# A change to a kernel

A Trainium2 kernel in raw Bass. Each change is traced through the code before it is run; then its result is given, and at the end why.

## The inputs

The reference program's inputs, by name, type and shape:

~~~text
x: float32 [6250, 64]
src: int32 [206250]
dst: int32 [206250]
edge_attr_64: float32 [206250, 64]
L0_gnn_u: float32 [16, 32]
L0_gnn_W1: float32 [128, 128]
L0_gnn_b1: float32 [128]
L0_gnn_W2: float32 [128, 128]
L0_gnn_b2: float32 [128]
L0_gnn_Wa: float32 [128, 224]
L0_gnn_ba: float32 [128]
L0_gnn_Wb: float32 [64, 128]
L0_gnn_bb: float32 [64]
~~~

## The kernel

This version passes the check below. Lines that stand in the diff are not repeated here, as marked.

~~~python
import concourse.bass as bass
from concourse import mybir
from contextlib import ExitStack
N, E, D, H, DU = 6250, 206250, 64, 128, 32
P = 128
TILE = 128
TPG = 4
GE = TILE * TPG
UNROLL = 8
STEPS = -(-E // (GE * UNROLL))
NG = -(-E // GE)
# ... lines 12 to 18 stand in the diff
NCH = RB // RCH
HALVES = [(0, 7), (7, NCH)]
C = H + 1
# ... lines 22 to 30 stand in the diff
    ACT = mybir.ActivationFunctionType
    AX = mybir.AxisListType
    ds = bass.ds
    table = nc.dram_tensor("p_table", (NROWS, H), f32, kind="Internal").ap()
    sums = nc.dram_tensor("sums", (NSETS * NROWS, C), f32, kind="Internal").ap()
    ctx = ExitStack()
    with ctx:
        def sb(name, shape, dt):
            return ctx.enter_context(nc.sbuf_tensor(name, shape, dt))
        def sem(name):
            return ctx.enter_context(nc.semaphore(name))
# ... lines 42 to 56 stand in the diff
        o2 = o1 + 4 * TPG * C
        X = regA[:, o2:o2 + GRING * TPG * H].rearrange("p (s t f) -> p s t f", s=GRING, f=H)
# ... lines 59 to 73 stand in the diff
        h2 = sb("h2", [P, 2, TPG, C], f32)
        cnt = sb("cnt", [P, UNROLL, TPG], f32)
        extra = sb("extra", [P, 2, TPG], f32)
        idx = sb("idx", [P, UNROLL, TPG], i32)
        gidx = sb("gidx", [P, GRING, TPG], i32)
        zeros = sb("zeros", [P, C * 10], f32)
        ident = sb("ident", [P, P], f32)
# ... lines 81 to 96 stand in the diff
        u0 = sb("u0", [DU, 1], f32)
        b1b = sb("b1b", [P, H], f32)
        b2b = sb("b2b", [P, H], f32)
        b2w = sb("b2w", [P, 2, H], f32)
        b2p = sb("b2p", [P, 3, H], bf16)
        b2R = sb("b2R", [P, TPG, H], bf16)
        bac = sb("bac", [H, 1], f32)
        biasz = sb("biasz", [H, 1], f32)
        bbb = sb("bbb", [P, D], f32)
        stat = sb("stat", [P, 5, RB], f32)
        viol = sb("viol", [P, 6], f32)
        mode = sb("mode", [1, 1], i32)
        rc = sb("rc", [P, 2, RCH], f32)
# ... lines 110 to 116 stand in the diff
        bank = ctx.enter_context(nc.psum_tensor("bank", [P, 8, 512], f32))
        psDst, psSrc = bank[:, 0, :], bank[:, 1, :]
        def psL1(s):
            return bank[:, 2 + s, :]
        def psL2(s):
            return bank[:, 4 + s, :]
        psSum = bank[:, 6:8, 0:2 * C]
        x_in = [sem(f"x_in{n}") for n in range(2)]
        src_rows_in = sem("src_rows_in")
        dst_rows_in = sem("dst_rows_in")
        src_cols_in = sem("src_cols_in")
        dst_cols_in = sem("dst_cols_in")
        base_in = sem("base_in")
        w1_in = sem("w1_in")
        w2_in = sem("w2_in")
        b2_in = sem("b2_in")
        wz_in = sem("wz_in")
        consts = sem("consts")
        zeroed = sem("zeroed")
        sums_zeroed = sem("sums_zeroed")
        dve_step = sem("dve_step")
        act_step = sem("act_step")
        ln_centred = sem("ln_centred")
        ln_squared = sem("ln_squared")
        ln_var = sem("ln_var")
        ln_std = sem("ln_std")
        h_ready = sem("h_ready")
        hT_psum = sem("hT_psum")
        hT_ready = sem("hT_ready")
        p_psum = sem("p_psum")
        p_ready = sem("p_ready")
        table_stored = sem("table_stored")
        far_ready = sem("far_ready")
# ... lines 150 to 156 stand in the diff
        home_ready = sem("home_ready")
        sel_ready = sem("sel_ready")
        b2_ready = sem("b2_ready")
        xbb_ready = sem("xbb_ready")
        zb_psum = sem("zb_psum")
        biasz_ready = sem("biasz_ready")
        ea_in = [sem(f"ea_in{q}") for q in range(4)]
        win_in = [sem(f"win_in{q}") for q in range(UNROLL)]
        bcast_done = sem("bcast_done")
        oh_ready = sem("oh_ready")
        mask_ready = sem("mask_ready")
        extra_ready = sem("extra_ready")
        idx_ready = sem("idx_ready")
        l1_done = sem("l1_done")
        h1_ready = sem("h1_ready")
        l2_done = sem("l2_done")
        h2_ready = sem("h2_ready")
        sum_done = sem("sum_done")
        scat_ready = sem("scat_ready")
        added = [sem(f"added{k}") for k in range(NSETS)]
        gidx_ready = sem("gidx_ready")
# ... lines 178 to 183 stand in the diff
        z_psum = sem("z_psum")
        z_ready = sem("z_ready")
        o_psum = sem("o_psum")
        o_ready = sem("o_ready")
        stored = sem("stored")
        block = ctx.enter_context(nc.Block())
        def live(i, j):
            return not isinstance(i, int) or 0 <= UNROLL * i + j < NG
        def wait(eng, s, value):
            if not isinstance(value, int) or value > 0:
                eng.wait_ge(s, value)
        def run_steps(eng, step, lead, lag):
            for j in range(-lead, UNROLL):
                step(0, j)
            with eng.Fori(1, STEPS - 1) as i:
                for j in range(UNROLL):
                    step(i, j)
            for j in range(UNROLL + lag):
                step(STEPS - 1, j)
        @block.sync
        def _(sp):
            x_v = x.rearrange("(p r) f -> p r f", p=P)
# ... lines 206 to 224 stand in the diff
            def step(i, j):
                if not live(i, j):
                    return
                g = UNROLL * i + j
                if j % 2 == 0:
                    wait(sp, l1_done, g - UNROLL + 2)
                    sp.dma_start(R[0:D, j:j + 2, :], ea[ds(4 * i + j // 2, 1)].rearrange("o f (q e) -> (o f) q e", q=2)).then_inc(ea_in[j // 2], 16)
                wait(sp, l1_done, g - UNROLL + 1)
                wait(sp, table_stored, 32)
                row = sp.value_load(base[0:1, ds(g, 1)], min_val=0, max_val=N - 1)
                sp.dma_start(L[D:P, j, :], table[ds(row, WIN), :]).then_inc(win_in[j], 16)
            run_steps(sp, step, 0, 0)
# ... lines 237 to 249 stand in the diff
            nc.gpsimd.memset(ident[:, :], 0.0).then_inc(consts, 1)
            nc.gpsimd.memset(tri[:, :], 1.0).then_inc(consts, 1)
# ... lines 252 to 279 stand in the diff
            pool.reg_load(nought, zeros[0:1, 0:1].bitcast(i32))
            def step(i, j, general):
                if general and live(i, j + GLEAD):
                    s = (j + GLEAD) % GRING
                    n = UNROLL * i + j + GLEAD
                    wait(pool, gathered[s], 16 * TPG * (UNROLL // GRING * i + (j + GLEAD) // GRING))
                    wait(pool, l1_done, n - GRING + 1)
                    nc.gpsimd.tensor_copy(gidx[:, s, :], dstI[:, ds(TPG * n, TPG)]).then_inc(gidx_ready, 1)
                    pool.wait_ge(gidx_ready, n + 1)
                    pool.reg_add(bound, nought, NROWS - 1)
                    for t in range(TPG):
                        nc.gpsimd.indirect_dma_start(out=X[:, s, t, :], out_offset=None, in_=table,
                                                     in_offset=bass.IndirectOffsetOnAxis(ap=gidx[:, s, t:t + 1], axis=0), bounds_check=bound).then_inc(gathered[s], 16)
                if not live(i, j) or j < 0:
                    return
                g = UNROLL * i + j
                for t in range(TPG):
                    k = (TPG * j + t) % NSETS
                    wait(pool, added[k], 16 * (UNROLL * TPG // NSETS * i + (TPG * j + t) // NSETS))
                    if t == 0:
                        pool.wait_ge(idx_ready, g + 1)
                        pool.wait_ge(scat_ready, g + 1)
                    pool.reg_add(bound, nought, NSETS * NROWS - 1)
                    nc.gpsimd.indirect_dma_start(out=sums, out_offset=bass.IndirectOffsetOnAxis(ap=idx[:, j, t:t + 1], axis=0),
                                                 in_=scat[:, j % 4, t, :], in_offset=None, bounds_check=bound,
                                                 compute_op=ALU.add).then_inc(added[k], 16)
            general = pool.value_load(mode[0:1, 0:1], min_val=0, max_val=1)
            with pool.If(general == 0):
# ... lines 308 to 318 stand in the diff
            with nc.allow_non_contiguous_dma("two columns of a float per partition"):
# ... lines 320 to 356 stand in the diff
            def step(i, j):
                if live(i, j):
                    g = UNROLL * i + j
                    act.wait_ge(l1_done, g + 1)
                    wait(act, l2_done, g - 1)
                    nc.scalar.activation(h1[:, j % 2, :], psL1(j % 2), ACT.Relu).then_inc(h1_ready, 1)
                if live(i, j - 1):
                    g = UNROLL * i + j - 1
                    act.wait_ge(l2_done, g + 1)
                    wait(act, sum_done, g - 1)
                    nc.scalar.activation(h2[:, (j - 1) % 2, :, 0:H], psL2((j - 1) % 2).rearrange("p (t f) -> p t f", t=TPG), ACT.Relu).then_inc(h2_ready, 1)
                if live(i, j - 2):
                    g = UNROLL * i + j - 2
                    act.wait_ge(sum_done, g + 1)
                    for t in range(TPG):
                        n = TPG * (j - 2 - 4) + t
                        wait(act, added[n % NSETS], 16 * (UNROLL * TPG // NSETS * i + n // NSETS + 1))
                    nc.scalar.activation(scat[:, (j - 2) % 4, :, :].rearrange("p (a t) c -> p a (t c)", a=2), psSum, ACT.Copy).then_inc(scat_ready, 1)
            run_steps(act, step, 0, 2)
            for c in range(NCH + 2):
                if c < NCH:
                    act.wait_ge(aggT_psum, c + 1)
                    if c >= 2:
                        act.wait_ge(z_psum, c - 1)
                    nc.scalar.activation(aggT[:, c % 2, :], bank[:, c % 2, :], ACT.Copy).then_inc(aggT_ready, 1)
                if 1 <= c <= NCH:
                    act.wait_ge(z_psum, c)
                    if c >= 3:
                        act.wait_ge(o_psum, c - 2)
                    nc.scalar.activation(zT[:, (c - 1) % 2, :], bank[:, 2 + (c - 1) % 2, :], ACT.Relu, bias=biasz[:, :]).then_inc(z_ready, 1)
        @block.vector
        def _(dve):
            V = nc.vector
            count = [0]
            def link(ins):
                count[0] += 1
                ins.then_inc(dve_step, 1)
                dve.wait_ge(dve_step, count[0])
            half = (WIN - 1) / 2
            V.memset(zeros[:, :], 0.0).then_inc(zeroed, 1)
# ... lines 397 to 403 stand in the diff
                dve.wait_ge(x_in[n], 16)
                link(V.tensor_reduce(stat[:, 0, r0:r1], x_sb[:, r0:r1, :], axis=AX.X, op=ALU.add))
                link(V.tensor_scalar(stat[:, 3, r0:r1], stat[:, 0, r0:r1], 1.0 / D, None, ALU.mult))
                V.tensor_tensor(h_sb[:, r0:r1, :], x_sb[:, r0:r1, :], stat[:, 3, r0:r1].unsqueeze(2).broadcast_to([P, r1 - r0, D]), ALU.subtract).then_inc(ln_centred, 1)
            for n, (c0, c1) in enumerate(HALVES):
# ... lines 409 to 419 stand in the diff
            link(V.tensor_tensor(b2w[:, 1, :], b2w[:, 0, :], b2p[:, 1, :], ALU.subtract))
            link(V.tensor_copy(b2p[:, 2, :], b2w[:, 1, :]))
            link(V.tensor_scalar(b2w[:, 0, :], b2p[:, 0, :], ident[:, 0:1], None, ALU.mult))
# ... lines 423 to 443 stand in the diff
            def step(i, j):
                if live(i, j):
                    g = UNROLL * i + j
                    dve.wait_ge(bcast_done, g + 1)
                    wait(dve, l1_done, g - UNROLL + 1)
                    V.tensor_scalar(R[D:P, j, :], psDst[D:P, :], oh_row[D:P, :], None, ALU.is_equal).then_inc(oh_ready, 1)
                    wait(dve, sum_done, g - 3)
                    for t in range(TPG):
                        mask = V.scalar_tensor_tensor(out=S[:, j % 4, t, :], in0=psSrc[:, t * TILE:(t + 1) * TILE], scalar=srcF[:, ds(TPG * g + t, 1)],
                                                      in1=tri[:, :], op0=ALU.is_equal, op1=ALU.mult, accum_out=cnt[:, j, t:t + 1])
                    mask.then_inc(mask_ready, 1)
                if live(i, j - 1):
                    g = UNROLL * i + j - 1
                    dve.wait_ge(mask_ready, g + 1)
                    wait(dve, idx_ready, g - 1)
                    V.scalar_tensor_tensor(out=extra[:, (j - 1) % 2, :], in0=cnt[:, (j - 1) % UNROLL, :], scalar=1.5, in1=toscrap[:, ds(TPG * g, TPG)],
                                           op0=ALU.is_gt, op1=ALU.mult).then_inc(extra_ready, 1)
                if live(i, j - 2):
                    g = UNROLL * i + j - 2
                    dve.wait_ge(extra_ready, g + 1)
                    wait(dve, scat_ready, g - 3)
# ... lines 465 to 496 stand in the diff
                        if c == c0:
# ... lines 498 to 519 stand in the diff
            pe.wait_ge(biasz_ready, 1)
            pe.wait_ge(p_ready, NCH)
            def step(i, j, general):
                if live(i, j) and j >= 0:
                    g = UNROLL * i + j
                    pe.wait_ge(oh_ready, g + 1)
                    pe.wait_ge(ea_in[j // 2], 16 * (i + 1))
                    pe.wait_ge(win_in[j], 16 * (i + 1))
                    wait(pe, h1_ready, g - 1)
                    if not general:
                        T.matmul(psL1(j % 2), L[:, j, :], R[:, j, :], start=True, stop=True).then_inc(l1_done, 1)
                    else:
                        T.matmul(psL1(j % 2), L[:, j, :], R[:, j, :], start=True, stop=False)
                        pe.wait_ge(gathered[j % GRING], 16 * TPG * (UNROLL // GRING * i + j // GRING + 1))
                        for t in range(TPG):
                            last = T.matmul(psL1(j % 2)[:, t * TILE:(t + 1) * TILE], X[:, j % GRING, t, :], ident[:, :], start=False, stop=t == TPG - 1)
                        last.then_inc(l1_done, 1)
                if live(i, j - 1) and j - 1 >= -1:
                    g = UNROLL * i + j - 1
                    s = (j - 1) % 2
                    pe.wait_ge(h1_ready, g + 1)
                    wait(pe, h2_ready, g - 1)
                    T.matmul(psL2(s), onesb[:, :], b2R[:, :, :].rearrange("p t f -> p (t f)"), start=True, stop=False)
                    for t in range(TPG):
                        last = T.matmul(psL2(s)[:, t * H:(t + 1) * H], h1[:, s, t * TILE:(t + 1) * TILE], w2[:, :], start=False, stop=t == TPG - 1)
                    last.then_inc(l2_done, 1)
                if live(i, j - 2):
                    g = UNROLL * i + j - 2
                    pe.wait_ge(h2_ready, g + 1)
                    pe.wait_ge(mask_ready, g + 1)
                    wait(pe, scat_ready, g)
                    for t in range(TPG):
                        last = T.matmul(bank[:, 6 + t // 2, (t % 2) * C:(t % 2 + 1) * C], S[:, (j - 2) % 4, t, :], h2[:, (j - 2) % 2, t, :], start=True, stop=True)
# ... lines 553 to 565 stand in the diff
            with pe.If(general == 1):
                run_steps(pe, lambda i, j: step(i, j, True), 2, 2)
            pe.wait_ge(scat_ready, NG)
            for c in range(NCH + 2):
                if c < NCH:
                    pe.wait_ge(agg_ready, c + 1)
                    if c >= 2:
                        pe.wait_ge(aggT_ready, c - 1)
                    for r in range(RCH):
                        last = T.transpose(bank[:, c % 2, r * P:(r + 1) * P], agg[:, c % 2, r, :], ident[:, :])
                    last.then_inc(aggT_psum, 1)
                if 1 <= c <= NCH:
                    n = c - 1
# ... lines 579 to 586 stand in the diff
                    if n >= 2:
                        pe.wait_ge(o_ready, n - 1)
                    for r in range(RCH):
                        last = T.matmul(bank[:, 4 + n % 2, r * D:(r + 1) * D], zT[:, n % 2, r * P:(r + 1) * P], wb[:, :], start=True, stop=True)
                    last.then_inc(o_psum, 1)
def kernel(x, src, dst, edge_attr_64, L0_gnn_u, L0_gnn_W1, L0_gnn_b1, L0_gnn_W2, L0_gnn_b2, L0_gnn_Wa, L0_gnn_ba, L0_gnn_Wb, L0_gnn_bb):
    import numpy as np
    import concourse.bacc as bacc
    from concourse.bass_utils import run_bass_kernel_spmd
# ... lines 596 to 610 stand in the diff
        "b1": np.asarray(L0_gnn_b1),
        "w2t": np.ascontiguousarray(np.asarray(L0_gnn_W2).T),
        "b2": np.asarray(L0_gnn_b2),
        "wat": np.ascontiguousarray(np.asarray(L0_gnn_Wa).T),
        "ba": np.asarray(L0_gnn_ba),
        "wbt": np.ascontiguousarray(np.asarray(L0_gnn_Wb).T),
        "bb": np.asarray(L0_gnn_bb),
    }
    nc = bacc.Bacc("TRN2", target_bir_lowering=False, num_devices=1)
    args = {}
    for name, a in arrays.items():
        args[name] = nc.dram_tensor(f"in_{name}", a.shape, mybir.dt.from_np(a.dtype), kind="ExternalInput").ap()
    out = nc.dram_tensor("out", (NROWS, D), mybir.dt.float32, kind="ExternalOutput").ap()
    build(nc, out=out, **args)
    r = run_bass_kernel_spmd(nc, [{f"in_{name}": a for name, a in arrays.items()}], core_ids=[0])
    return r.results[0]["out"][:N]
~~~

## The check

Each version is built for the chip and then run in the instruction-level simulator with its race detector on. The run must end, and the outputs must be finite and agree with the reference within bounds. A version can fail by a data race, a semaphore race, a deadlock, NaN or inf, wrong values, a read of memory that it has not written, or a refusal by the build. The simulator fills memory that was never written with NaN and refuses most reads of bytes that still belong to an earlier tile.

## Change 1, to the kernel above

~~~diff
--- before.py
+++ after.py
@@ -12,7 +12,7 @@
 NT = NG * TPG
 PAIRS = -(-NG // 2)
 WIN = 64
-SELP = 64
+GPP = 4
 RB = -(-N // (P * 4)) * 4
 NROWS = P * RB
 RCH = 4
@@ -22,9 +22,10 @@
 SCRAP = N
 GRING, GLEAD = 4, 3
 NACC = 4
+OLAG = 8
 NSETS = 4
 EPS = 1e-5
-assert STEPS <= SELP and N + P < NROWS and N + WIN <= NROWS
+assert NG <= P * GPP and N + P < NROWS and N + WIN <= NROWS
 def build(nc, x, src_cols, dst_cols, src_rows, dst_rows, ea, u, w1t, b1, w2t, b2, wat, ba, wbt, bb, out):
     f32, bf16, i32 = mybir.dt.float32, mybir.dt.bfloat16, mybir.dt.int32
     ALU = mybir.AluOpType
@@ -42,15 +43,14 @@
         x_sb = sb("x_sb", [P, RB, D], f32)
         h_sb = sb("h_sb", [P, RB, D], f32)
         o_sb = h_sb
-        hT_all = sb("hT", [P, NROWS], f32)
-        hT = hT_all[0:D, :]
-        sq = hT_all[:, NROWS - RB * D:NROWS].rearrange("p (r f) -> p r f", f=D)
-        RW = UNROLL * GE
+        hT = sb("hT", [P, NCH, RCH // 2, P], f32)
+        sq = sb("sq", [P, RB, D], f32)
+        RW = GPP * GE
         KC = RCH * C
         regA = sb("regA", [P, max(2 * RW, 4 * 2 * GE + 4 * TPG * C + GRING * TPG * H)], f32)
         src_ri = regA[:, 0:RW].bitcast(i32).rearrange("p (b e) -> p b e", e=GE)
         src_rf = regA[:, 0:RW].rearrange("p (b e) -> p b e", e=GE)
-        dst_ri = regA[0:SELP, RW:2 * RW].bitcast(i32).rearrange("p (b e) -> p b e", e=GE)
+        dst_ri = regA[:, RW:2 * RW].bitcast(i32).rearrange("p (b e) -> p b e", e=GE)
         R = regA[:, 0:4 * 2 * GE].rearrange("p (q e) -> p q e", q=UNROLL)
         o1 = 4 * 2 * GE
         scat = regA[:, o1:o1 + 4 * TPG * C].rearrange("p (s t c) -> p s t c", s=4, c=C)
@@ -59,15 +59,16 @@
         regB = sb("regB", [P, max(RB * H, NACC * NSETS * KC)], f32)
         p_sb = regB[:, 0:RB * H].rearrange("p (r f) -> p r f", f=H)
         SA = regB[:, 0:NACC * NSETS * KC].rearrange("p (s k c) -> p s k c", s=NACC, k=NSETS)
-        srcR = sb("srcR", [P, UNROLL, GE], bf16)
-        dstR = sb("dstR", [P, UNROLL, GE], bf16)
-        far = hT_all[0:SELP, 0:RW // 2].bitcast(bf16)
+        srcH = sb("srcH", [P, GPP, GE], bf16)
+        srcL = sb("srcL", [P, GPP, GE], bf16)
+        dstR = sb("dstR", [P, GPP, GE], bf16)
+        far = sq.rearrange("p r f -> p (r f)")[:, 0:RW // 2].bitcast(bf16)
         srcI = sb("srcI", [P, NT], i32)
         srcF = sb("srcF", [P, NT], f32)
         home = sb("home", [P, NT], f32)
         toscrap = sb("toscrap", [P, NT], f32)
         dstI = sb("dstI", [P, NT], i32)
-        base = sb("base", [1, SELP * UNROLL], i32)
+        base = sb("base", [1, P * GPP], i32)
         L = sb("L", [P, UNROLL, H], f32)
         S = sb("S", [P, 4, TPG, TILE], f32)
         h1 = sb("h1", [P, 2, GE], f32)
@@ -81,16 +82,16 @@
         tri = sb("tri", [P, P], f32)
         onesf = sb("onesf", [P, P], f32)
         onesb = sb("onesb", [P, P], bf16)
-        sel = sb("sel", [P, SELP], bf16)
+        sel = sb("sel", [P, P], bf16)
         winrow = sb("winrow", [P, 1], f32)
         oh_row = sb("oh_row", [P, 1], f32)
         scrapc = sb("scrapc", [P, 1], f32)
         epsc = sb("epsc", [P, 1], f32)
         midc = sb("midc", [P, 2], f32)
         tabrow = sb("tabrow", [P, TPG], f32)
-        w1x = sb("w1x", [D, H], f32)
+        w1x = sb("w1x", [P, 2, H], f32)
         w2 = sb("w2", [H, H], f32)
-        wax = sb("wax", [D, H], f32)
+        wax = sb("wax", [P, H], f32)
         waa = sb("waa", [H, H], f32)
         wau = sb("wau", [DU, H], f32)
         wb = sb("wb", [H, D], f32)
@@ -110,7 +111,8 @@
         def take(width, at=[0]):
             at[0] += width
             return regA[:, at[0] - width:at[0]]
-        s2, s1 = take(2 * KC), take(KC)
+        s2 = take(2 * 2 * KC).rearrange("p (s k) -> p s k", s=2)
+        s1 = take(KC)
         agg = take(2 * GE).rearrange("p (s r f) -> p s r f", s=2, f=H)
         aggT = take(2 * GE).rearrange("p (s e) -> p s e", s=2)
         zT = take(2 * GE).rearrange("p (s e) -> p s e", s=2)
@@ -150,7 +152,7 @@
         viol_sum = sem("viol_sum")
         mode_ready = sem("mode_ready")
         src_high = sem("src_high")
-        srcR_ready = sem("srcR_ready")
+        srcL_ready = sem("srcL_ready")
         dstR_ready = sem("dstR_ready")
         srcF_ready = sem("srcF_ready")
         toscrap_ready = sem("toscrap_ready")
@@ -178,6 +180,7 @@
         gathered = [sem(f"gathered{s}") for s in range(GRING)]
         acc_in = [sem(f"acc_in{s}") for s in range(NACC)]
         s2_done = sem("s2_done")
+        s1_done = sem("s1_done")
         agg_ready = sem("agg_ready")
         aggT_psum = sem("aggT_psum")
         aggT_ready = sem("aggT_ready")
@@ -206,19 +209,32 @@
             for n, (c0, c1) in enumerate(HALVES):
                 sp.dma_start(x_sb[:, RCH * c0:RCH * c1, :], x_v[:, RCH * c0:RCH * c1, :]).then_inc(x_in[n], 16)
             sp.dma_start(dst_ri, dst_rows).then_inc(dst_rows_in, 16)
-            sp.dma_start(src_ri[0:SELP, :, :], src_rows).then_inc(src_rows_in, 16)
-            sp.dma_start(src_ri[SELP:P, :, :], src_rows).then_inc(src_rows_in, 16)
-            sp.dma_start(w1x[:, :], w1t[0:D, :]).then_inc(w1_in, 16)
+            sp.dma_start(src_ri, src_rows).then_inc(src_rows_in, 16)
+            sp.wait_ge(consts, 11)
+            for q in range(2):
+                sp.dma_start(w1x[q * D:(q + 1) * D, q, :], w1t[0:D, :]).then_inc(w1_in, 16)
             sp.dma_start(b1b[:, :], b1.partition_broadcast(P)).then_inc(w1_in, 16)
             sp.dma_start(L[0:D, :, :], w1t[D:2 * D, :].unsqueeze(1).broadcast_to([D, UNROLL, H])).then_inc(w2_in, 16)
             sp.dma_start(w2[:, :], w2t).then_inc(w2_in, 16)
             with nc.allow_non_contiguous_dma("first dst of each group"):
                 sp.dma_start(base[0:1, :], dst_rows[:, :, 0:1].rearrange("(a s) b o -> a (s b o)", a=1)).then_inc(base_in, 16)
-            table_v = table.rearrange("(p r) f -> p r f", p=P)
-            for c0, c1 in HALVES:
+            def zero(k):
+                sp.dma_start(sums[k * NROWS // 2:(k + 1) * NROWS // 2, :].rearrange("(p a b) c -> p a (b c)", p=P, b=2),
+                             zeros[:, 0:2 * C].unsqueeze(1).broadcast_to([P, RB // 4, 2 * C])).then_inc(sums_zeroed, 16)
+            def store_p(n):
+                c0, c1 = HALVES[n]
                 sp.wait_ge(p_ready, c1)
                 sp.dma_start(table_v[:, RCH * c0:RCH * c1, :], p_sb[:, RCH * c0:RCH * c1, :]).then_inc(table_stored, 16)
-            sp.wait_ge(srcR_ready, 1)
+            table_v = table.rearrange("(p r) f -> p r f", p=P)
+            sp.wait_ge(zeroed, 1)
+            for k in range(5):
+                zero(k)
+            store_p(0)
+            zero(5)
+            store_p(1)
+            zero(6)
+            zero(7)
+            sp.wait_ge(srcL_ready, 1)
             sp.wait_ge(dstR_ready, 1)
             sp.wait_ge(base_in, 16)
             sp.wait_ge(w2_in, 32)
@@ -237,13 +253,15 @@
             for k in range(NSETS):
                 sp.wait_ge(added[k], 16 * -(-(NT - k) // NSETS))
             sums_v = sums.rearrange("(k p r) c -> p k (r c)", k=NSETS, p=P)
-            for c in range(NCH):
-                wait(sp, s2_done, c - NACC + 1)
-                sp.dma_start(SA[:, c % NACC, :, :], sums_v[:, :, c * KC:(c + 1) * KC]).then_inc(acc_in[c % NACC], 16)
             out_v = out.rearrange("(p r) f -> p r f", p=P)
-            for c in range(NCH):
-                sp.wait_ge(o_ready, c + 1)
-                sp.dma_start(out_v[:, RCH * c:RCH * (c + 1), :], o_sb[:, RCH * c:RCH * (c + 1), :]).then_inc(stored, 16)
+            for c in range(NCH + OLAG):
+                if c < NCH:
+                    wait(sp, s2_done, c - NACC + 1)
+                    sp.dma_start(SA[:, c % NACC, :, :], sums_v[:, :, c * KC:(c + 1) * KC]).then_inc(acc_in[c % NACC], 16)
+                if c >= OLAG:
+                    n = c - OLAG
+                    sp.wait_ge(o_ready, n + 1)
+                    sp.dma_start(out_v[:, RCH * n:RCH * (n + 1), :], o_sb[:, RCH * n:RCH * (n + 1), :]).then_inc(stored, 16)
             sp.wait_ge(stored, 16 * NCH)
         @block.gpsimd
         def _(pool):
@@ -252,28 +270,28 @@
             nc.gpsimd.memset(onesf[:, :], 1.0).then_inc(consts, 1)
             nc.gpsimd.memset(onesb[:, :], 1.0).then_inc(consts, 1)
             nc.gpsimd.memset(h2[:, :, :, H:C], 1.0).then_inc(consts, 1)
+            nc.gpsimd.memset(w1x[:, :, :], 0.0).then_inc(consts, 1)
             nc.gpsimd.iota(winrow[:, :], [[0, 1]], base=-D, channel_multiplier=1, allow_small_or_imprecise_dtypes=True).then_inc(consts, 1)
             nc.gpsimd.iota(scrapc[:, :], [[0, 1]], base=SCRAP, channel_multiplier=1, allow_small_or_imprecise_dtypes=True).then_inc(consts, 1)
             nc.gpsimd.iota(tabrow[:, :], [[NROWS, TPG]], base=0, channel_multiplier=0, allow_small_or_imprecise_dtypes=True).then_inc(consts, 1)
-            pool.wait_ge(consts, 8)
+            pool.wait_ge(consts, 9)
             nc.gpsimd.affine_select(out=ident[:, :], in_=ident[:, :], compare_op=ALU.not_equal, fill=1.0, base=0,
                                     pattern=[[-1, P]], channel_multiplier=1).then_inc(consts, 1)
             nc.gpsimd.affine_select(out=tri[:, :], in_=tri[:, :], compare_op=ALU.is_ge, fill=0.0, base=0,
                                     pattern=[[-1, P]], channel_multiplier=1).then_inc(consts, 1)
+            pool.wait_ge(consts, 11)
+            pool.wait_ge(ln_centred, 2)
+            pool.wait_ge(wz_in, 16 * 8)
+            nc.gpsimd.tensor_tensor(x_sb[:, :, :], x_sb[:, :, :], bbb[:, :].unsqueeze(1).broadcast_to([P, RB, D]), ALU.add).then_inc(xbb_ready, 1)
             pool.wait_ge(src_high, 2)
-            pool.wait_ge(consts, 10)
-            nc.gpsimd.tensor_tensor(srcR[SELP:P], src_rf[SELP:P], srcR[SELP:P], ALU.subtract).then_inc(srcR_ready, 1)
+            nc.gpsimd.tensor_tensor(srcL[:, :, :], src_rf, srcH[:, :, :], ALU.subtract).then_inc(srcL_ready, 1)
             pool.wait_ge(srcF_ready, 1)
-            pool.wait_ge(srcR_ready, 1)
             nc.gpsimd.tensor_tensor(home[:, :].rearrange("p (g t) -> p g t", t=TPG), srcF[:, :].rearrange("p (g t) -> p g t", t=TPG),
                                     tabrow[:, :].unsqueeze(1).broadcast_to([P, NG, TPG]), ALU.add).then_inc(home_ready, 1)
-            pool.wait_ge(ln_centred, 2)
-            pool.wait_ge(wz_in, 16 * 7)
-            nc.gpsimd.tensor_tensor(x_sb[:, :, :], x_sb[:, :, :], bbb[:, :].unsqueeze(1).broadcast_to([P, RB, D]), ALU.add).then_inc(xbb_ready, 1)
             pool.wait_ge(mode_ready, 1)
             pool.wait_ge(table_stored, 32)
             pool.wait_ge(dst_cols_in, 16)
-            pool.wait_ge(sums_zeroed, 16 * NSETS)
+            pool.wait_ge(sums_zeroed, 16 * 2 * NSETS)
             nought = pool.alloc_register("nought")
             bound = pool.alloc_register("bound")
             pool.wait_ge(zeroed, 1)
@@ -308,11 +326,17 @@
                 run_steps(pool, lambda i, j: step(i, j, False), 0, 0)
             with pool.If(general == 1):
                 run_steps(pool, lambda i, j: step(i, j, True), GLEAD, 0)
+            for c in range(NCH):
+                s = c % NACC
+                pool.wait_ge(acc_in[s], 16 * (c // NACC + 1))
+                wait(pool, s1_done, c - 1)
+                nc.gpsimd.tensor_tensor(s2[:, c % 2, :], SA[:, s, 0:2, :].rearrange("p k c -> p (k c)"), SA[:, s, 2:4, :].rearrange("p k c -> p (k c)"), ALU.add).then_inc(s2_done, 1)
         @block.scalar
         def _(act):
             act.dma_start(b2b[:, :], b2.partition_broadcast(P)).then_inc(b2_in, 16)
             act.dma_start(srcI[:, :], src_cols).then_inc(src_cols_in, 16)
-            act.dma_start(wax[:, :], wat[0:D, :]).then_inc(wz_in, 16)
+            act.dma_start(wax[0:D, :], wat[0:D, :]).then_inc(wz_in, 16)
+            act.dma_start(wax[D:2 * D, :], wat[0:D, :]).then_inc(wz_in, 16)
             act.dma_start(waa[:, :], wat[D:D + H, :]).then_inc(wz_in, 16)
             act.dma_start(wau[:, :], wat[D + H:D + H + DU, :]).then_inc(wz_in, 16)
             act.dma_start(wb[:, :], wbt).then_inc(wz_in, 16)
@@ -320,37 +344,33 @@
                 act.dma_start(u0[:, :], u[0:1, :].rearrange("a k -> k a")).then_inc(wz_in, 16)
                 act.dma_start(bac[:, :], ba.rearrange("(k a) -> k a", a=1)).then_inc(wz_in, 16)
             act.dma_start(bbb[:, :], bb.partition_broadcast(P)).then_inc(wz_in, 16)
+            act.dma_start(dstI[:, :], dst_cols).then_inc(dst_cols_in, 16)
             act.wait_ge(ln_centred, 1)
             (a0, a1), (a2, a3) = [(RCH * c0, RCH * c1) for c0, c1 in HALVES]
             nc.scalar.activation(sq[:, a0:a1, :], h_sb[:, a0:a1, :], ACT.Square).then_inc(ln_squared, 1)
             act.wait_ge(ln_centred, 2)
             nc.scalar.activation(sq[:, a2:a3, :], h_sb[:, a2:a3, :], ACT.Square).then_inc(ln_squared, 1)
-            act.wait_ge(src_rows_in, 32)
-            nc.scalar.activation(srcR[:, :, :], src_ri, ACT.Copy).then_inc(src_high, 1)
-            act.wait_ge(src_high, 1)
-            nc.scalar.activation(src_rf[SELP:P], src_ri[SELP:P], ACT.Copy).then_inc(src_high, 1)
             act.wait_ge(ln_var, 1)
             nc.scalar.activation(stat[:, 2, a0:a1], stat[:, 1, a0:a1], ACT.Sqrt, bias=epsc[:, :], scale=1.0 / D).then_inc(ln_std, 1)
             act.wait_ge(ln_var, 2)
             nc.scalar.activation(stat[:, 2, a2:a3], stat[:, 1, a2:a3], ACT.Sqrt, bias=epsc[:, :], scale=1.0 / D).then_inc(ln_std, 1)
+            act.wait_ge(src_rows_in, 16)
+            nc.scalar.activation(srcH[:, :, :], src_ri, ACT.Copy).then_inc(src_high, 1)
+            act.wait_ge(src_high, 1)
+            nc.scalar.activation(src_rf, src_ri, ACT.Copy).then_inc(src_high, 1)
+            for c in range(NCH):
+                act.wait_ge(hT_psum, c + 1)
+                nc.scalar.activation(hT[:, c, :, :], bank[:, c % 2, 0:RCH // 2 * P].rearrange("p (q e) -> p q e", e=P), ACT.Copy).then_inc(hT_ready, 1)
             act.wait_ge(dstR_ready, 1)
             act.wait_ge(zeroed, 4)
-            nc.scalar.activation(far, dstR[0:SELP].rearrange("p b e -> p (b e)"), ACT.Abs, bias=midc[0:SELP, 0:1]).then_inc(act_step, 1)
+            nc.scalar.activation(far, dstR[:, :, :].rearrange("p b e -> p (b e)"), ACT.Abs, bias=midc[:, 0:1]).then_inc(act_step, 1)
             act.wait_ge(act_step, 1)
-            nc.scalar.activation(far, far, ACT.Relu, bias=midc[0:SELP, 1:2], accum_out=viol[0:SELP, 1:2]).then_inc(far_ready, 1)
+            nc.scalar.activation(far, far, ACT.Relu, bias=midc[:, 1:2], accum_out=viol[:, 1:2]).then_inc(far_ready, 1)
             act.wait_ge(far_ready, 1)
-            for c in range(NCH):
-                act.wait_ge(hT_psum, c + 1)
-                nc.scalar.activation(hT[:, c * GE:(c + 1) * GE], bank[0:D, c % 2, :], ACT.Copy).then_inc(hT_ready, 1)
-            act.wait_ge(zeroed, 4)
-            act.dma_start(dstI[:, :], dst_cols).then_inc(dst_cols_in, 16)
-            for k in range(NSETS):
-                act.dma_start(sums[k * NROWS:(k + 1) * NROWS, :].rearrange("(p a b) c -> p a (b c)", p=P, b=4),
-                              zeros[:, 0:4 * C].unsqueeze(1).broadcast_to([P, RB // 4, 4 * C])).then_inc(sums_zeroed, 16)
             act.wait_ge(src_cols_in, 16)
             nc.scalar.activation(srcF[:, :], srcI[:, :], ACT.Copy).then_inc(srcF_ready, 1)
             act.wait_ge(srcF_ready, 1)
-            act.wait_ge(consts, 10)
+            act.wait_ge(consts, 11)
             nc.scalar.activation(toscrap[:, :], srcF[:, :], ACT.Identity, bias=scrapc[:, :], scale=-1.0).then_inc(toscrap_ready, 1)
             act.wait_ge(zb_psum, 1)
             nc.scalar.activation(biasz[:, :], bank[:, 6, 0:1], ACT.Identity, bias=bac[:, :]).then_inc(biasz_ready, 1)
@@ -397,7 +417,6 @@
             V.memset(epsc[:, :], EPS).then_inc(zeroed, 1)
             V.memset(midc[:, 0:1], -half)
             V.memset(midc[:, 1:2], -half - 0.5).then_inc(zeroed, 1)
-            V.memset(dstR[SELP:P, :, :], 0.0)
             V.memset(viol[:, :], 0.0).then_inc(zeroed, 1)
             for n, (c0, c1) in enumerate(HALVES):
                 r0, r1 = RCH * c0, RCH * c1
@@ -409,11 +428,17 @@
                 r0, r1 = RCH * c0, RCH * c1
                 dve.wait_ge(ln_squared, n + 1)
                 V.tensor_reduce(stat[:, 1, r0:r1], sq[:, r0:r1, :], axis=AX.X, op=ALU.add).then_inc(ln_var, 1)
+            for n, (c0, c1) in enumerate(HALVES):
+                r0, r1 = RCH * c0, RCH * c1
+                dve.wait_ge(ln_std, n + 1)
+                link(V.reciprocal(stat[:, 4, r0:r1], stat[:, 2, r0:r1]))
+                V.scalar_tensor_tensor(out=h_sb[:, r0:r1, :], in0=h_sb[:, r0:r1, :], scalar=0.0, in1=stat[:, 4, r0:r1].unsqueeze(2).broadcast_to([P, r1 - r0, D]),
+                                       op0=ALU.max, op1=ALU.mult).then_inc(h_ready, 1)
             dve.wait_ge(dst_rows_in, 16)
-            V.tensor_tensor(dstR[0:SELP], dst_ri, dst_ri[:, :, 0:1].broadcast_to([SELP, UNROLL, GE]), ALU.subtract).then_inc(dstR_ready, 1)
-            dve.wait_ge(consts, 10)
+            V.tensor_tensor(dstR[:, :, :], dst_ri, dst_ri[:, :, 0:1].broadcast_to([P, GPP, GE]), ALU.subtract).then_inc(dstR_ready, 1)
+            dve.wait_ge(consts, 11)
             dve.wait_ge(b2_in, 16)
-            V.tensor_tensor(sel[:, :], ident[:, 0:SELP], ident[:, SELP:2 * SELP], ALU.add).then_inc(sel_ready, 1)
+            V.tensor_copy(sel[:, :], ident[:, :]).then_inc(sel_ready, 1)
             link(V.tensor_copy(b2p[:, 0, :], b2b[:, :]))
             link(V.tensor_tensor(b2w[:, 0, :], b2b[:, :], b2p[:, 0, :], ALU.subtract))
             link(V.tensor_copy(b2p[:, 1, :], b2w[:, 0, :]))
@@ -423,21 +448,15 @@
             link(V.scalar_tensor_tensor(out=b2w[:, 1, :], in0=b2p[:, 1, :], scalar=ident[:, 1:2], in1=b2w[:, 0, :], op0=ALU.mult, op1=ALU.add))
             link(V.scalar_tensor_tensor(out=b2w[:, 0, :], in0=b2p[:, 2, :], scalar=ident[:, 2:3], in1=b2w[:, 1, :], op0=ALU.mult, op1=ALU.add))
             V.tensor_copy(b2R[:, :, :], b2w[:, 0, :].unsqueeze(1).broadcast_to([P, TPG, H])).then_inc(b2_ready, 1)
-            for n, (c0, c1) in enumerate(HALVES):
-                r0, r1 = RCH * c0, RCH * c1
-                dve.wait_ge(ln_std, n + 1)
-                link(V.reciprocal(stat[:, 4, r0:r1], stat[:, 2, r0:r1]))
-                V.scalar_tensor_tensor(out=h_sb[:, r0:r1, :], in0=h_sb[:, r0:r1, :], scalar=0.0, in1=stat[:, 4, r0:r1].unsqueeze(2).broadcast_to([P, r1 - r0, D]),
-                                       op0=ALU.max, op1=ALU.mult).then_inc(h_ready, 1)
+            dve.wait_ge(w1_in, 48)
+            for c in range(NCH):
+                dve.wait_ge(p_psum, c + 1)
+                V.tensor_tensor(p_sb[:, RCH * c:RCH * (c + 1), :], bank[:, 2 + c % 2, :].rearrange("p (r f) -> p r f", r=RCH),
+                                b1b[:, :].unsqueeze(1).broadcast_to([P, RCH, H]), ALU.add).then_inc(p_ready, 1)
             dve.wait_ge(viol_sum, 1)
             link(V.tensor_scalar(viol[:, 2:3], bank[:, 7, 0:1], 0.0, None, ALU.is_gt))
             V.tensor_copy(mode[0:1, 0:1], viol[0:1, 2:3]).then_inc(mode_ready, 1)
             link(V.scalar_tensor_tensor(out=oh_row[:, :], in0=viol[:, 2:3], scalar=-1e6, in1=winrow[:, :], op0=ALU.mult, op1=ALU.add))
-            dve.wait_ge(w1_in, 32)
-            for c in range(NCH):
-                dve.wait_ge(p_psum, c + 1)
-                V.tensor_tensor(p_sb[:, RCH * c:RCH * (c + 1), :], bank[:, 2 + c % 2, :].rearrange("p (r f) -> p r f", r=RCH),
-                                b1b[:, :].unsqueeze(1).broadcast_to([P, RCH, H]), ALU.add).then_inc(p_ready, 1)
             dve.wait_ge(srcF_ready, 1)
             dve.wait_ge(toscrap_ready, 1)
             dve.wait_ge(home_ready, 1)
@@ -465,32 +484,27 @@
                     V.tensor_tensor(idx[:, (j - 2) % UNROLL, :], extra[:, (j - 2) % 2, :], home[:, ds(TPG * g, TPG)], ALU.add).then_inc(idx_ready, 1)
             run_steps(dve, step, 0, 2)
             dve.wait_ge(xbb_ready, 1)
-            for c in range(NCH + 2):
+            for c in range(NCH + 3):
                 if c < NCH:
-                    s = c % NACC
-                    dve.wait_ge(acc_in[s], 16 * (c // NACC + 1))
-                    V.tensor_tensor(s2, SA[:, s, 0:2, :].rearrange("p k c -> p (k c)"), SA[:, s, 2:4, :].rearrange("p k c -> p (k c)"), ALU.add).then_inc(s2_done, 1)
                     dve.wait_ge(s2_done, c + 1)
-                    link(V.tensor_tensor(s1, s2[:, 0:KC], s2[:, KC:2 * KC], ALU.add))
+                    V.tensor_tensor(s1, s2[:, c % 2, 0:KC], s2[:, c % 2, KC:2 * KC], ALU.add).then_inc(s1_done, 1)
+                    dve.wait_ge(s1_done, c + 1)
                     s1v = s1.rearrange("p (r c) -> p r c", r=RCH)
                     link(V.tensor_scalar(rc[:, 0, :], s1v[:, :, H], 1.0, None, ALU.max))
                     link(V.reciprocal(rc[:, 1, :], rc[:, 0, :]))
-                    if c >= 2:
-                        dve.wait_ge(aggT_psum, c - 1)
+                    wait(dve, aggT_psum, c - 1)
                     V.tensor_tensor(agg[:, c % 2, :, :], s1v[:, :, 0:H], rc[:, 1, :].unsqueeze(2).broadcast_to([P, RCH, H]), ALU.mult).then_inc(agg_ready, 1)
                     dve.wait_ge(agg_ready, c + 1)
-                if c >= 2:
-                    n = c - 2
+                if c >= 3:
+                    n = c - 3
                     dve.wait_ge(o_psum, n + 1)
                     V.tensor_tensor(o_sb[:, RCH * n:RCH * (n + 1), :], bank[:, 4 + n % 2, 0:RCH * D].rearrange("p (r f) -> p r f", r=RCH),
                                     x_sb[:, RCH * n:RCH * (n + 1), :], ALU.add).then_inc(o_ready, 1)
         @block.tensor
         def _(pe):
             T = nc.tensor
-            pe.wait_ge(consts, 10)
-            pe.wait_ge(w1_in, 32)
-            pe.wait_ge(far_ready, 1)
-            T.matmul(bank[:, 7, 0:1], onesf[:, :], viol[:, 1:2], start=True, stop=True).then_inc(viol_sum, 1)
+            pe.wait_ge(consts, 11)
+            pe.wait_ge(w1_in, 48)
             for c in range(NCH + 1):
                 if c < NCH:
                     for n, (c0, _) in enumerate(HALVES):
@@ -498,22 +512,25 @@
                             pe.wait_ge(h_ready, n + 1)
                     if c >= 2:
                         pe.wait_ge(hT_ready, c - 1)
-                    for r in range(RCH):
-                        last = T.transpose(bank[0:D, c % 2, r * P:(r + 1) * P], h_sb[:, RCH * c + r, :], ident[:, :])
+                    for q in range(RCH // 2):
+                        r = RCH * c + 2 * q
+                        last = T.transpose(bank[:, c % 2, q * P:(q + 1) * P], h_sb[:, r:r + 2, :].rearrange("p r f -> p (r f)"), ident[:, :])
                     last.then_inc(hT_psum, 1)
                 if c >= 1:
                     n = c - 1
                     pe.wait_ge(hT_ready, n + 1)
                     if n >= 2:
                         pe.wait_ge(p_ready, n - 1)
-                    for r in range(RCH):
-                        last = T.matmul(bank[:, 2 + n % 2, r * H:(r + 1) * H], hT[:, n * GE + r * P:n * GE + (r + 1) * P], w1x[:, :], start=True, stop=True)
+                    for q in range(RCH // 2):
+                        last = T.matmul(bank[:, 2 + n % 2, 2 * q * H:2 * (q + 1) * H], hT[:, n, q, :], w1x[:, :, :].rearrange("p s f -> p (s f)"), start=True, stop=True)
                     last.then_inc(p_psum, 1)
-            pe.wait_ge(wz_in, 16 * 7)
+            pe.wait_ge(far_ready, 1)
+            T.matmul(bank[:, 7, 0:1], onesf[:, :], viol[:, 1:2], start=True, stop=True).then_inc(viol_sum, 1)
+            pe.wait_ge(wz_in, 16 * 8)
             T.matmul(bank[:, 6, 0:1], wau[:, :], u0[:, :], start=True, stop=True).then_inc(zb_psum, 1)
             pe.wait_ge(sel_ready, 1)
             pe.wait_ge(b2_ready, 1)
-            pe.wait_ge(srcR_ready, 1)
+            pe.wait_ge(srcL_ready, 1)
             pe.wait_ge(dstR_ready, 1)
             pe.wait_ge(w2_in, 32)
             pe.wait_ge(mode_ready, 1)
@@ -553,13 +570,14 @@
                     last.then_inc(sum_done, 1)
                 if live(i, j + 2):
                     g = UNROLL * i + j + 2
-                    jj = (j + 2) % UNROLL
-                    col = i + (j + 2) // UNROLL
+                    b = (j + 2) % GPP
+                    col = UNROLL // GPP * i + (j + 2) // GPP
                     one = sel[:, ds(col, 1)].broadcast_to([P, P])
                     wait(pe, oh_ready, g)
-                    T.matmul(psDst, one, dstR[:, jj, :], start=True, stop=True)
+                    T.matmul(psDst, one, dstR[:, b, :], start=True, stop=True)
                     wait(pe, mask_ready, g)
-                    T.matmul(psSrc, one, srcR[:, jj, :], start=True, stop=True).then_inc(bcast_done, 1)
+                    T.matmul(psSrc, one, srcH[:, b, :], start=True, stop=False)
+                    T.matmul(psSrc, one, srcL[:, b, :], start=False, stop=True).then_inc(bcast_done, 1)
             general = pe.value_load(mode[0:1, 0:1], min_val=0, max_val=1)
             with pe.If(general == 0):
                 run_steps(pe, lambda i, j: step(i, j, False), 2, 2)
@@ -579,8 +597,11 @@
                     pe.wait_ge(aggT_ready, n + 1)
                     if n >= 2:
                         pe.wait_ge(z_ready, n - 1)
-                    T.matmul(bank[:, 2 + n % 2, :], wax[:, :], hT[:, n * GE:(n + 1) * GE], start=True, stop=False)
-                    T.matmul(bank[:, 2 + n % 2, :], waa[:, :], aggT[:, n % 2, :], start=False, stop=True).then_inc(z_psum, 1)
+                    T.matmul(bank[:, 2 + n % 2, :], waa[:, :], aggT[:, n % 2, :], start=True, stop=False)
+                    for s in range(2):
+                        z_half = bank[:, 2 + n % 2, :].rearrange("p (q s e) -> p q s e", q=RCH // 2, s=2)[:, :, s, :]
+                        last = T.matmul(z_half, wax[s * D:(s + 1) * D, :], hT[s * D:(s + 1) * D, n, :, :], start=False, stop=s == 1)
+                    last.then_inc(z_psum, 1)
                 if c >= 2:
                     n = c - 2
                     pe.wait_ge(z_ready, n + 1)
@@ -596,15 +617,15 @@
     def pad(a, n, fill):
         a = np.asarray(a)
         return np.concatenate([a, np.full((n - a.shape[0],) + a.shape[1:], fill, a.dtype)])
-    rows = SELP * UNROLL * GE
+    rows = P * GPP * GE
     src_p = pad(src, rows, NROWS - 1)
     dst_p = pad(dst, rows, N - 1)
     arrays = {
         "x": pad(x, NROWS, 0),
         "src_cols": np.ascontiguousarray(src_p[:NT * TILE].reshape(NT, TILE).T),
         "dst_cols": np.ascontiguousarray(dst_p[:NT * TILE].reshape(NT, TILE).T),
-        "src_rows": src_p.reshape(SELP, UNROLL, GE),
-        "dst_rows": dst_p.reshape(SELP, UNROLL, GE),
+        "src_rows": src_p.reshape(P, GPP, GE),
+        "dst_rows": dst_p.reshape(P, GPP, GE),
         "ea": np.ascontiguousarray(pad(edge_attr_64, PAIRS * 2 * GE, 0).reshape(PAIRS, 2 * GE, D).transpose(0, 2, 1)),
         "u": np.asarray(L0_gnn_u),
         "w1t": np.ascontiguousarray(np.asarray(L0_gnn_W1).T),
~~~

### Trace

1. The diff, hunk by hunk.
 - Constants: `SELP` gives way to `GPP = 4`; `OLAG = 8` is added; the assert becomes `NG <= P * GPP`.
 - SBUF: `hT` becomes [P,13,2,128]. `sq` gets its own tensor and `far` aliases it. `RW` halves. `srcR` splits into `srcH`/`srcL`. `sel`, `w1x`, `wax` and `s2` change shape. Semaphores `srcL_ready` and `s1_done` are added.
 - SP: full-height row loads, `w1x` in two blocks, zeroing of `sums` moved here, and loads and stores interleaved at the end.
 - Pool: `w1x` memset, reordered adds, and the `s2` sum.
 - ACT: doubled `wax`, reordered copies.
 - DVE: reordered prologue, and a tail one trip longer.
 - PE: paired transposes and matmuls, a split src broadcast, and a z product in three matmuls.
 - Host: array shapes.

2. Sizes. RB=52, NROWS=6656, NCH=13, NG=403, and P*GPP=512. `regA` stays at 8208 floats. `hT`+`sq` take 13312+13312 bytes, equal to the old `hT_all`. The bf16 rows fall from 16384 to 12288 bytes, while `sel` and `w1x` add 640. The total falls. `take` uses 2064+516+3*1024=5652 floats, inside `regA`.

3. Is the group addressing right? Row p holds groups 4p to 4p+3. `b = (j + 2) % GPP` and `col = UNROLL // GPP * i + (j + 2) // GPP`. First trip, i=0, j=-2: b=0, col=0. Middle, i=3, j=5: group 31, b=3, col=7, and 4*7+3=31. Last group 402, i=50, j=0: b=2, col=100. `sel` is now the identity, so one row is picked, and all 128 rows of `dstR`, `srcH` and `srcL` are written. The residue of a 13-bit source is at most 16, exact in bf16, and the start=True/start=False pair adds both halves. Correct.

4. Does a region get overwritten early? `far` covers `sq`; its writer waits on `dstR_ready`, and ACT has already waited on `ln_var` 2, after both reductions. `R` covers `src_rf` and `dst_ri`; SP waits for `srcL_ready` and `dstR_ready` before its first load. In place, `activation(src_rf, src_ri, ...)` follows `wait_ge(src_high, 1)`, and Pool waits for 2. All closed.

5. Counts. `consts`: six memsets, three iotas, two selects make 11; Pool's inner wait is 9. `w1_in`: two blocks and `b1b` make 48, as awaited. `wz_in`: wax twice, waa, wau, wb, u0, bac, bbb make 8*16. `sums_zeroed`: eight DMAs make 128, as Pool awaits. Each zeroing covers 3328 rows = 128*13*2, and `zeros[:, 0:2 * C]` is 258 wide of 1290. `zeroed` 1 is the `zeros` memset. The `w1x` DMAs wait for `consts` 11, after its memset.

6. Can the prologue lock? SP blocks on `p_ready` 7 with x, rows, weights and base already issued. DVE reaches the p loop after `h_ready`, `dst_rows_in` and `b2_in`, none of which depends on the store. ACT copies `hT` before it waits on `dstR_ready`, which DVE raises before the p loop. PE reaches `far_ready` after its loop, and DVE waits for `viol_sum` only after its loop. `home` needs `srcF`, which needs no Pool result except `consts`. No cycle.

7. Paired h transform. The transpose of `h_sb[:, r:r + 2, :]` puts h[p, r+s, f] at partition 64s+f. Block-diagonal `w1x` gives columns s*H+f, so q=0 fills 0..255 and q=1 fills 256..511 in the order DVE reads as `(r f)`. Banks 0/1 are freed by `hT_ready` c-1 and banks 2/3 by `p_ready` n-1. Closed.

8. Final sums. Pool writes `s2[:, c % 2]` after `s1_done` c-1; at c=2 that is 1, the read of chunk 0. SP reloads slot 0 at c=4 after `s2_done` 1. DVE waits for `s1_done` c+1 before `s1v`, and for `agg_ready` before the next `s1`. `regA` reuse follows all `added` counts through `acc_in`. DVE takes output n at c=n+3, and PE produces it at its c=n+2, which needs `agg_ready` n+3, set at DVE c=n+2. SP at c=8 awaits output 0 with chunks 0 to 8 issued; at c=12 it awaits output 4, which needs chunk 7. No lock.

9. z product. `T.matmul(bank[:, 2 + n % 2, :], waa..., start=True, stop=False)` uses 128 rows and sets every column's bit. Then for s=0 `wax[0:64]` with `hT[0:64]`, and for s=1 `wax[64:128]` with `hT[64:128]`, both with start=False. For n=0, s=0 writes bank 2 columns 0..127 and 256..383, and s=1 writes 128..255 and 384..511. aggT's column order is r*P+p with r=2q+s, so the values fit.

10. Are the two halves ordered in the bank? Contraction is 64 rows in each, starting at partitions 0 and 64, so they are different row tiles of the array. The Trainium skill's tensor engine page says matmuls in distinct row groups run concurrently, starting about 4 ns apart. Its PSUM page says different row tiles may not access one bank at the same time, that software must order them, and that two such writes of one tiling mode into one bank and quadrant raise the collision even though both come from TensorE. Both halves write all 128 partitions of bank 2, hence the same quadrants; disjoint columns do not help. Between them there is no wait and no full-height matmul: the increment sits only on `last`. The same pair recurs for n=1..12 in banks 3 and 2.

11. Did an earlier pair in this kernel do that? The old code had a single `wax` matmul from row 0 after the full-height `waa`. The other printed matmuls contract 128 rows, except the lone `wau` one with 32, so step 9 introduces the first pair of row tiles in one bank. The skill does not say whether the simulator models this.

12. Weighing. Addressing, counts, aliasing and progress all close. What remains is the unordered pair of row-tile writes into one PSUM bank in the z product, met in every final chunk. It is a bank conflict if the detector tracks row tiles; if PE is taken as a plain in-order queue, the version passes with right values. The forecast is a PSUM conflict reported as a race, with substantial doubt.

Verdict before the run: it fails with a data race (chance of passing: 45 in 100).

### Result

The version failed with a data race.

~~~text
PsumBankConflict: PSUM bank conflict (core 0): PE WRITE(bank) and the earlier PE WRITE(bank) both use PSUM bank 2, partitions 0-31, and nothing orders them: the earlier instruction is PE instruction #5303 and engine PE is only synchronized with PE instructions through #5297. PSUM collision: two Tensor Engine matmuls from different row tiles (stationary operands at SBUF partitions 0 and 64, tiling mode 64x128) write the same PSUM bank quadrant (partitions 0-127 and 0-127) without ordering. The PE array runs different row tiles of one tiling mode concurrently; on trn2 this is NRT error 1004 (PSUM_COLLISION) at 4 or more fp32 columns per matmul and silently wrong sums at 1-2 columns.
Prior Instruction I-3855 :  PE Matmult out=[dt.float32@bank_set+1024:[[4096, 128], [256, 2], [1, 128]]] in=[dt.float32@hT_set:[[3328, 64], [1, 256]], dt.float32@wax_set:[[128, 64], [1, 128]]] start_tensor_calc=False stop_tensor_calc=False tile_size=(64, 128) tile_position=(0, 0) 
Current Instruction I-3856 :  PE Matmult out=[dt.float32@bank_set+1152:[[4096, 128], [256, 2], [1, 128]]] in=[dt.float32@hT_set+212992:[[3328, 64], [1, 256]], dt.float32@wax_set+8192:[[128, 64], [1, 128]]] start_tensor_calc=False stop_tensor_calc=True tile_size=(64, 128) tile_position=(64, 0)  update:S[z_psum]++1
~~~

## Trying a fix

Step 10 found it: I-3855 (`wax` rows 0-63, position (0, 0)) and I-3856 (rows 64-127, position (64, 0)) write bank 2 unordered, #5303 lying past #5297. The second half must wait for the first's completion; a semaphore between them keeps the packed `hT`.

~~~diff
--- before.py
+++ after.py
@@ -186,4 +186,5 @@
         aggT_ready = sem("aggT_ready")
         z_psum = sem("z_psum")
+        z_low = sem("z_low")
         z_ready = sem("z_ready")
         o_psum = sem("o_psum")
@@ -602,4 +603,7 @@
                         z_half = bank[:, 2 + n % 2, :].rearrange("p (q s e) -> p q s e", q=RCH // 2, s=2)[:, :, s, :]
                         last = T.matmul(z_half, wax[s * D:(s + 1) * D, :], hT[s * D:(s + 1) * D, n, :, :], start=False, stop=s == 1)
+                        if s == 0:
+                            last.then_inc(z_low, 1)
+                            pe.wait_ge(z_low, n + 1)
                     last.then_inc(z_psum, 1)
                 if c >= 2:
~~~

Each chunk raises `z_low` once, on the completed s=0 matmul, and PE waits for n + 1 before s=1, so the two row tiles are ordered. The next increment follows that wait, so it races with nothing, and the wait needs only an instruction already issued. One semaphore more is used. The remaining risk is a fault in later chunks or the final stores, which the stopped run never reached; steps 8 and 9 speak against one. Chance of passing: 91 in 100.

The patched version passed the check.

The pass confirms that the second half waits for the first: the patch cures the fault. The wait stands in PE's own stream, so it also holds PE's later instructions until the first half is complete. It gives up the overlap of the two halves in the array; the paired transposes, the packed `hT` and the doubled `wax` stay. The later chunks and the final stores now run to the end, though the patched version was not run on a chip.

## Why change 1 failed

The deciding rule is in the message and on the Trainium skill's PSUM page: different row tiles of one tiling mode may not write one bank quadrant unordered, and disjoint columns give no protection. The old kernel issued one 64-row `wax` matmul per chunk, at row 0, so no 64-row tile at another row met it.

A chip would be harmed too: by that page a collision of such writes ends with an error at the width used here, 256 columns per matmul.

The trace in hindsight. The verdict before the run was right. Step 10 decided it.

Step 11 is false in "after the full-height `waa`": the old code issued `wax` first with `start=True, stop=False`, then `waa` with `start=False, stop=True`. If its "other printed matmuls contract 128 rows" covers the old code, that is false too, since the old p matmuls used `hT` and `w1x` of D=64 rows, all at row 0.

The result settles the doubt left in steps 11 and 12: the checker does model row tiles.

To carry over. When two matmuls of one tiling mode run on different row tiles, as when a contraction is split over stationary operands at partitions 0 and 64, check whether their outputs share a PSUM bank and quadrant without ordering; disjoint columns do not separate them.
